# A change to a kernel

A Trainium2 kernel in raw Bass. Each change is traced through the code before it is run; then its result is given, and at the end why.

## The inputs

From the reference program:

~~~python
kernel_name = 'mk_adj_resnorm_d2_adj_r2_dfb6c8'
~~~

The reference program's inputs, by name, type and shape:

~~~text
x: float32 [128, 64, 384]
adj: float32 [128, 64, 64]
L0_gnn_wq: float32 [384, 384]
L0_gnn_bq: float32 [384]
L0_gnn_wk: float32 [384, 384]
L0_gnn_bk: float32 [384]
L0_gnn_wv: float32 [384, 384]
L0_gnn_bv: float32 [384]
L0_gnn_wo: float32 [384, 384]
L0_gnn_bo: float32 [384]
L0_gnn_w1: float32 [384, 1536]
L0_gnn_b1: float32 [1536]
L0_gnn_w2: float32 [1536, 384]
L0_gnn_b2: float32 [384]
L0_gnn_alpha1: float32 [384]
L0_gnn_gamma1: float32 [384]
L0_gnn_alpha2: float32 [384]
L0_gnn_gamma2: float32 [384]
L1_gnn_Wl: float32 [2, 384, 384]
L1_gnn_bl: float32 [2, 384]
L1_gnn_Ws: float32 [2, 384, 384]
L1_gnn_bs: float32 [2, 384]
L1_gnn_Wr: float32 [2, 384, 384]
L1_gnn_br: float32 [2, 384]
L1_gnn_ln_w: float32 [2, 384]
L1_gnn_ln_b: float32 [2, 384]
~~~

## The kernel

This version passes the check below. Parts that the changes do not touch are left out, as marked.

~~~python
from contextlib import ExitStack
import numpy as np
import concourse.bass as bass
from concourse import mybir
F32 = mybir.dt.float32
F32R = mybir.dt.float32r
ALU = mybir.AluOpType
ACT = mybir.ActivationFunctionType
AX_X = mybir.AxisListType.X
P = 128
GRAPHS, NODES, D = 128, 64, 384
TOKENS = GRAPHS * NODES
TILES = 2
STEP = TILES * P
STEPS = TOKENS // STEP
KC = D // P
HEADS = 8
DH = D // HEADS
FF = 1536
FC = FF // P
LAYERS = 2
QK_SCALE = float(DH) ** -0.5
U_SCALE = float(D) ** -0.5
RMS_EPS = 1e-6
NORM_EPS = 1e-5
CTX_EPS = 1e-12
# ... lines 27 to 34 stand in the diff
C_COLS = C_B1 + FC
R_BO, R_A1, R_G1, R_B2, R_A2, R_G2 = range(6)
class Signal:
    def __init__(self, sem, per_step=1, unit=1):
        self.sem, self.per_step, self.unit = sem, per_step, unit
    def prime(self, eng):
        eng.sem_inc(self.sem, self.per_step * self.unit)
    def wait(self, eng, step, k=None):
        k = self.per_step - 1 if k is None else k
        count = (step * self.per_step + (self.per_step + k + 1)) * self.unit
        if not isinstance(count, int) or count > 0:
            eng.wait_ge(self.sem, count)
def latest(j):
    return min(j + 1, STEPS - 1) if isinstance(j, int) else j + 1
def pipeline(eng, body):
    body(0, 0, None, None, 1)
    body(1, 1, 0, None, 2)
    with eng.Fori(2, STEPS - 1) as i:
        body(i, i, i - 1, i - 2, i + 1)
    body(STEPS - 1, STEPS - 1, STEPS - 2, STEPS - 3, None)
    body(STEPS, None, STEPS - 1, STEPS - 2, None)
    body(STEPS + 1, None, None, STEPS - 1, None)
def attention_block(nc, x, xT, adj, weights, cols, rows, ident, mid):
    ctx = ExitStack()
    with ctx:
        def sb(name, shape, dt=F32):
            return ctx.enter_context(nc.sbuf_tensor(name, shape, dt))
        def sig(name, per_step=1, unit=1):
            return Signal(ctx.enter_context(nc.semaphore("a_" + name)), per_step, unit)
# ... lines 64 to 66 left out
        w_lo = sb("w_lo", [P, WROWS, D], F32R)
        w1_hi = w_hi[:, W1:W2, :].rearrange("p (k c) d -> p k (c d)", k=KC)
        w1_lo = w_lo[:, W1:W2, :].rearrange("p (k c) d -> p k (c d)", k=KC)
        col = sb("col", [P, C_COLS])
        row = sb("row", [P, 6, D])
        idn = sb("idn", [P, P])
        half_power = sb("half_power", [P, TILES])
        x_in = sb("x_in", [P, TILES, D])
        xT_in = sb("xT_in", [P, KC, STEP])
        xT_hi = sb("xT_hi", [P, KC, STEP], F32R)
        xT_lo = sb("xT_lo", [P, KC, STEP], F32R)
        bias = sb("bias", [P, TILES, P])
        q_piece = sb("q_piece", [P, NPIECE, STEP])
        kT = sb("kT", [P, KC, STEP])
        v = sb("v", [P, TILES, D])
        prob = sb("prob", [P, TILES, HEADS, P])
        peak = sb("peak", [P, TILES, HEADS])
        shift = sb("shift", [P, TILES, HEADS])
        total = sb("total", [P, TILES, HEADS])
# ... lines 86 to 92 stand in the diff
        res2 = sb("res2", [P, TILES, D])
        x_gamma = sb("x_gamma", [P, TILES, D])
        squares = sb("squares", [P, TILES, D])
        power1 = sb("power1", [P, TILES])
        scale1 = sb("scale1", [P, TILES])
        power2 = sb("power2", [P, TILES])
        scale2 = sb("scale2", [P, TILES])
        stats = sb("stats", [P, TILES, 6])
        moments = sb("moments", [P, TILES, 2])
        rstd = sb("rstd", [P, TILES])
        offset = sb("offset", [P, TILES])
        normed = sb("normed", [P, TILES, D])
        x1T_hi = sb("x1T_hi", [P, KC, STEP], F32R)
        x1T_lo = sb("x1T_lo", [P, KC, STEP], F32R)
        tanh = sb("tanh", [P, 2, STEP])
        half = sb("half", [P, 2, STEP])
        gate = sb("gate", [P, 2, STEP])
        h_hi = sb("h_hi", [P, 3, STEP], F32R)
        h_lo = sb("h_lo", [P, 3, STEP], F32R)
        work = ctx.enter_context(nc.psum_tensor("work", [P, 4, 512], F32))
        hidden = ctx.enter_context(nc.psum_tensor("hidden", [P, 2, 512], F32))
        y = ctx.enter_context(nc.psum_tensor("y", [P, 2, 512], F32))
        def low(k, n):
            return work[:, k:k + (n + 511) // 512, :].rearrange("p b n -> p (b n)")[:, 0:n]
        stage = prob[:, :, :, :].rearrange("p t h n -> p t (h n)")
        piece_in = [sem("piece_in0"), sem("piece_in1")]
        const_in, consts = sem("const_in"), sem("consts")
        w_rounded, w_left = sem("w_rounded"), sem("w_left")
        passed_dve, passed_pool = sem("passed_dve"), sem("passed_pool")
# ... lines 122 to 128 stand in the diff
        q_ready = sig("q_ready", KC)
        k_ready = sig("k_ready", KC)
        v_ready = sig("v_ready", TILES)
        q_act = sig("q_act", 2)
        q_dve = sig("q_dve", 1)
        k_copied = sig("k_copied", KC)
        v_copied = sig("v_copied", TILES)
        s_ready = sig("s_ready", TILES)
        s_biased = sig("s_biased", 2 * TILES)
        s_peak = sig("s_peak", 2 * TILES)
        s_shift = sig("s_shift", TILES)
        s_exp = sig("s_exp", TILES)
        s_share = sig("s_share", TILES)
        p_scaled = sig("p_scaled", TILES)
        pT_ready = sig("pT_ready", TILES)
        pT_act = sig("pT_act", TILES)
        pT_dve = sig("pT_dve", TILES)
        c_ready = sig("c_ready", TILES)
        c_act = sig("c_act", TILES)
        c_dve = sig("c_dve", TILES)
        c_rounded = sig("c_rounded", KC)
        c_left = sig("c_left", KC)
# ... lines 151 to 185 left out
        def _(sp):
            for s in (x_loaded, xT_loaded, bias_loaded, ctx_moved, stored):
                s.prime(sp)
            sp.dma_start(col[:, :], cols).then_inc(const_in, 16)
            sp.dma_start(row[:, :, :], rows).then_inc(const_in, 16)
            sp.dma_start(idn[:, :], ident).then_inc(const_in, 16)
            def load_xT(n):
                xT_left.wait(sp, n - 1)
                sp.wait_ge(consts, 2)
                sp.dma_start(xT_in[:, :, :], xT.rearrange("(k p) n -> p k n", p=P)[:, :, bass.ts(n, STEP)])\
                    .then_inc(xT_loaded.sem, 16)
            def load_bias(a):
                s_biased.wait(sp, a - 1)
                sp.wait_ge(consts, 2)
                for g in range(2):
                    lanes = slice(g * NODES, (g + 1) * NODES)
                    sp.dma_start(bias[lanes, :, lanes],
# ... lines 203 to 205 left out
                if n >= 2:
                    sp.wait_ge(w_left, n - 1)
                sp.dma_start(stage[:, n % 2, 0:2 * D], weights[:, n * 2 * D:(n + 1) * 2 * D])\
                    .then_inc(piece_in[n % 2], 16)
            sp.wait_ge(consts, 2)
            load_xT(0)
            def body(i, a, f, e, n):
                if a is not None:
                    load_bias(a)
                if n is not None:
                    load_xT(n)
                if a is not None:
                    x_gamma_done.wait(sp, a - 1)
                    sp.wait_ge(consts, 2)
                    sp.dma_start(x_in[:, :, :], x.rearrange("(s t p) d -> s p t d", t=TILES, p=P)[a])\
                        .then_inc(x_loaded.sem, 16)
                if e is not None:
                    z_normed.wait(sp, e)
                    sp.wait_ge(consts, 2)
                    sp.dma_start(mid.rearrange("(s t p) d -> s p t d", t=TILES, p=P)[e], normed[:, :, :])\
                        .then_inc(stored.sem, 16)
# ... lines 227 to 237 stand in the diff
        def _(pe):
            for s in (q_ready, k_ready, v_ready, s_ready, pT_ready, c_ready, o_ready, x1T_ready,
                      h_ready, h_used):
                s.prime(pe)
            pe.wait_ge(w_left, WROWS // 2)
            pe.wait_ge(const_in, 48)
            def product(out, left, right, ks):
                terms = [(k, u, w) for k in ks for u, w in ((0, 0), (0, 1), (1, 0))]
                for n, (k, u, w) in enumerate(terms):
                    mm = pe.matmul(out, left[u](k), right[w](k), start=(n == 0), stop=(n == len(terms) - 1))
                return mm
            def rows_of(w, r):
                return (lambda k: w_hi[:, r + k, :], lambda k: w_lo[:, r + k, :])
            def qk_chunk(a, w, m, bank):
                return product(low(bank, STEP),
                               (lambda k: w_hi[:, w + k, m * P:(m + 1) * P], lambda k: w_lo[:, w + k, m * P:(m + 1) * P]),
                               (lambda k: xT_hi[:, k, :], lambda k: xT_lo[:, k, :]), range(KC))
            def queries_keys(a):
                xT_left.wait(pe, a)
                pT_act.wait(pe, a - 1)
                pT_dve.wait(pe, a - 1)
                for m in range(KC):
                    if m == 2:
                        c_act.wait(pe, a - 1)
                        c_dve.wait(pe, a - 1)
# ... lines 263 to 267 left out
            def transpose_x1(f, a):
                if a is not None:
                    v_copied.wait(pe, a)
                for t in range(TILES):
                    x1_done.wait(pe, f, t)
                    for k in range(KC):
                        mm = pe.transpose(low(0, KC * STEP)[:, k * STEP + t * P:k * STEP + (t + 1) * P],
# ... lines 275 to 283 left out
            def scores(a, f, t):
# ... lines 285 to 291 left out
                s = low(2, HEADS * P)
                for h in range(HEADS):
                    if t == 1 and h % 4 == 0:
                        s_biased.wait(pe, a, h // 4)
                    own = [j for j, (head, _) in enumerate(PIECES) if head == h]
                    for j in own:
                        mm = pe.matmul(s[:, h * P:(h + 1) * P], q_piece[:, j, t * P:(t + 1) * P],
                                       kT[:, PIECES[j][1], t * P:(t + 1) * P], start=(j == own[0]), stop=(j == own[-1]))
                mm.then_inc(s_ready.sem, 1)
            def transpose_probs(a, f, t):
# ... lines 302 to 309 left out
                for h in range(HEADS):
                    mm = pe.transpose(low(0, HEADS * P)[:, h * P:(h + 1) * P], prob[:, t, h, :], idn[:, :])
                mm.then_inc(pT_ready.sem, 1)
            def contexts(a, t):
# ... lines 314 to 317 left out
                for h in range(HEADS):
                    base = 64 * (h % 2)
                    mm = pe.matmul(work[base:base + DH, 2 + t, (h // 2) * P:(h // 2 + 1) * P],
                                   v[:, t, h * DH:(h + 1) * DH], probT[:, h, :], start=True, stop=True)
                mm.then_inc(c_ready.sem, 1)
            def hidden_chunk(f, c):
# ... lines 324 to 328 left out
                product(hidden[:, c % 2, 0:STEP],
# ... lines 330 to 341 left out
            def output(a, keys_too):
                c_rounded.wait(pe, a)
                c_left.wait(pe, a)
# ... lines 345 to 347 left out
                for t in range(TILES):
                    token_major(low(2 + t, D), ctxT_hi, ctxT_lo, t, WO).then_inc(o_ready.sem, 1)
# ... lines 350 to 380 left out
        def _(act):
            for s in (xT_rounded, q_act, s_exp, pT_act, c_act, c_rounded, sq1, x1T_rounded, h_tanh,
# ... lines 383 to 386 left out
            def round_xT(n):
                xT_loaded.wait(act, n)
                v_ready.wait(act, n - 1)
                act.activation(xT_hi[:, :, :], xT_in[:, :, :], ACT.Copy).then_inc(xT_rounded.sem, 1)
            def query_pieces(a, m):
                q_ready.wait(act, a, m)
                if m == 0:
                    s_ready.wait(act, a - 1)
                own = [j for j, (_, c) in enumerate(PIECES) if c == m]
                for j in own:
                    ins = act.activation(q_piece[:, j, :], low(m, STEP), ACT.Identity,
                                         bias=col[:, C_BQ + j:C_BQ + j + 1], scale=col[:, C_MASK + j:C_MASK + j + 1])
                ins.then_inc(q_act.sem, 1)
            def exps(a, t, heads):
                if heads[0] == 0:
                    s_shift.wait(act, a, t)
                for h in heads:
                    ins = act.activation(prob[:, t, h, :], prob[:, t, h, :], ACT.Exp,
                                         bias=shift[:, t, h:h + 1], accum_out=total[:, t, h:h + 1])
                if heads[-1] == HEADS - 1:
                    ins.then_inc(s_exp.sem, 1)
            def copy_probT(a, t):
                pT_ready.wait(act, a, t)
                c_ready.wait(act, a - 1 if t == 0 else a, 1 - t)
                act.activation(probT[:, 0:4, :], work[:, 0, :].rearrange("p (h n) -> p h n", n=P), ACT.Copy)\
# ... lines 412 to 425 stand in the diff
                other.wait(act, last, t)
                act.activation(squares[:, t, :], buf[:, t, :], ACT.Square, accum_out=power[:, t:t + 1])\
                    .then_inc(done.sem, 1)
            def round_x1T(f):
                x1T_ready.wait(act, f)
                h_ready.wait(act, f - 1)
                act.activation(x1T_hi[:, :, :].rearrange("p k n -> p (k n)"), low(0, KC * STEP), ACT.Copy)\
                    .then_inc(x1T_rounded.sem, 1)
            def tanh_chunk(f, c):
                h_ready.wait(act, f, c)
                h_gate.wait(act, f, c - 2)
                act.activation(tanh[:, c % 2, :], hidden[:, c % 2, 0:STEP], ACT.Tanh,
                               bias=col[:, C_B1 + c:C_B1 + c + 1], scale=0.5).then_inc(h_tanh.sem, 1)
            def round_chunk(f, c):
                h_gate.wait(act, f, c)
                h_used.wait(act, f, c - 3)
                act.activation(h_hi[:, c % 3, :], gate[:, c % 2, :], ACT.Copy).then_inc(h_rounded.sem, 1)
            def norm_out(e):
                z_offset.wait(act, e)
                stored.wait(act, e - 1)
                for t in range(TILES):
                    act.activation(normed[:, t, :], res2[:, t, :], ACT.Identity, bias=offset[:, t:t + 1],
                                   scale=rstd[:, t:t + 1]).then_inc(z_normed.sem, 1)
# ... lines 449 to 487 left out
        def _(dve):
            for s in (xT_left, q_dve, k_copied, v_copied, s_biased, s_peak, s_shift, s_share, pT_dve,
                      c_dve, c_left, o_added, x1_scaled, x1T_left, h_half, h_gate, y_added, z_scaled,
                      z_done, z_stats, z_moments):
                s.prime(dve)
            dve.memset(bias[:, :, :], FAR).then_inc(consts, 1)
            dve.memset(half_power[:, :], -0.5).then_inc(consts, 1)
            dve.wait_ge(const_in, 48)
            dve.tensor_tensor(col[:, C_BQ:C_BQ + NPIECE], col[:, C_BQ:C_BQ + NPIECE], col[:, C_MASK:C_MASK + NPIECE],
                              ALU.mult).then_inc(consts, 1)
            dve.tensor_scalar(col[:, C_B1:C_B1 + FC], col[:, C_B1:C_B1 + FC], 0.5, None, ALU.mult)\
# ... lines 499 to 513 left out
            def query_pieces(a, m):
                q_ready.wait(dve, a, m)
                s_ready.wait(dve, a - 1)
                own = [j for j, (_, c) in enumerate(PIECES) if c == m]
                for j in own:
                    ins = dve.tensor_scalar(q_piece[:, j, :], low(m, STEP), col[:, C_MASK + j:C_MASK + j + 1],
                                            col[:, C_BQ + j:C_BQ + j + 1], ALU.mult, ALU.add)
                ins.then_inc(q_dve.sem, 1)
            def keys(a, m):
# ... lines 523 to 525 left out
                dve.tensor_scalar(kT[:, m, :], low((3 + m) % 4, STEP), col[:, C_BK + m:C_BK + m + 1], None, ALU.add)\
# ... lines 527 to 531 left out
            def bias_scores(a, t):
                s_ready.wait(dve, a, t)
                bias_loaded.wait(dve, a)
                pT_ready.wait(dve, a - 1, t)
                for g in range(2):
                    heads = slice(4 * g, 4 * g + 4)
                    dve.scalar_tensor_tensor(out=prob[:, t, heads, :], in0=work[:, 2 + g, :].rearrange("p (h n) -> p h n", n=P),
                                             scalar=QK_SCALE, in1=bias[:, t, None, :].broadcast_to([P, 4, P]),
                                             op0=ALU.mult, op1=ALU.add).then_inc(s_biased.sem, 1)
            def softmax_peak(a, t, g):
                s_biased.wait(dve, a, 2 * t + g)
                heads = slice(4 * g, 4 * g + 4)
                dve.tensor_reduce(peak[:, t, heads], prob[:, t, heads, :], AX_X, ALU.max).then_inc(s_peak.sem, 1)
                if g == 1:
                    s_peak.wait(dve, a, 2 * t + 1)
                    dve.tensor_scalar(shift[:, t, :], peak[:, t, :], -1.0, None, ALU.mult).then_inc(s_shift.sem, 1)
            def softmax_share(a, t):
                s_exp.wait(dve, a, t)
                dve.reciprocal(share[:, t, :], total[:, t, :]).then_inc(s_share.sem, 1)
            def copy_probT(a, t):
                pT_ready.wait(dve, a, t)
                c_ready.wait(dve, a - 1 if t == 0 else a, 1 - t)
                dve.tensor_copy(probT[:, 4:8, :], work[:, 1, :].rearrange("p (h n) -> p h n", n=P))\
# ... lines 555 to 568 stand in the diff
                o_ready.wait(dve, f, t)
                res1_started.wait(dve, f)
                dve.tensor_tensor(res1[:, t, :], low(2 + t, D), res1[:, t, :], ALU.add).then_inc(o_added.sem, 1)
            def scale_x1(f, t):
                rms1.wait(dve, f, t)
                dve.scalar_tensor_tensor(out=res1[:, t, :], in0=res1[:, t, :], scalar=scale1[:, t:t + 1],
                                         in1=row[:, R_A1, :], op0=ALU.mult, op1=ALU.mult).then_inc(x1_scaled.sem, 1)
            def left_x1T(f):
                x1T_rounded.wait(dve, f)
                h_ready.wait(dve, f - 1)
                dve.tensor_tensor(x1T_lo[:, :, :].rearrange("p k n -> p (k n)"), low(0, KC * STEP),
                                  x1T_hi[:, :, :].rearrange("p k n -> p (k n)").bitcast(F32), ALU.subtract)\
                    .then_inc(x1T_left.sem, 1)
            def gate_chunk(f, c):
                h_tanh.wait(dve, f, c)
                dve.tensor_scalar(half[:, c % 2, :], hidden[:, c % 2, 0:STEP], 0.5, col[:, C_B1 + c:C_B1 + c + 1],
                                  ALU.mult, ALU.add).then_inc(h_half.sem, 1)
                h_half.wait(dve, f, c)
                h_rounded.wait(dve, f, c - 2)
# ... lines 588 to 665 left out
        def _(pool):
# ... lines 667 to 671 left out
            def rms(f, t, done, power, scale, mean, ready):
                done.wait(pool, f, t)
# ... lines 674 to 677 left out
                pool.tensor_tensor(scale[:, t:t + 1], power[:, t:t + 1], half_power[:, 0:1], ALU.pow)\
# ... lines 679 to 715 left out
            def scale_probs(a, t):
                s_share.wait(pool, a, t)
                pool.tensor_tensor(prob[:, t, :, :], prob[:, t, :, :],
                                   share[:, t, :, None].broadcast_to([P, HEADS, P]), ALU.mult).then_inc(p_scaled.sem, 1)
# ... lines 720 to 750 left out
def graph_block(nc, mid, adj, weights, cols, rows, ident, masks, out):
    ctx = ExitStack()
    with ctx:
        def sb(name, shape, dt=F32):
            return ctx.enter_context(nc.sbuf_tensor("g_" + name, shape, dt))
        def sem(name):
            return ctx.enter_context(nc.semaphore("g_" + name))
        def sig(name, per_step=1, unit=1):
            return Signal(sem(name), per_step, unit)
# ... lines 760 to 763 left out
        col = sb("col", [P, 2 * KC])
# ... lines 765 to 772 left out
        hT = both(sb, "hT", [P, KC, STEP])
        hT_hi = both(sb, "hT_hi", [P, KC, STEP], F32R)
        hT_lo = both(sb, "hT_lo", [P, KC, STEP], F32R)
# ... lines 776 to 800 left out
        banks = ctx.enter_context(nc.psum_tensor("g_banks", [P, 8, 512], F32))
        wide = banks[:, 0:2, :].rearrange("p b n -> p (b n)")[:, 0:KC * STEP]
# ... lines 803 to 811 left out
        hT_copied = both(sig, "hT_copied")
        hT_rounded = both(sig, "hT_rounded")
        hT_left = both(sig, "hT_left")
        u_ready = both(sig, "u_ready")
        u_masked = both(sig, "u_masked")
        u_peak = both(sig, "u_peak")
        u_shift = both(sig, "u_shift")
        u_exp = both(sig, "u_exp")
        u_kept = both(sig, "u_kept")
        u_sum = both(sig, "u_sum")
        u_share = both(sig, "u_share")
        u_sided = both(sig, "u_sided")
        sT_ready = both(sig, "sT_ready")
        sT_rounded = both(sig, "sT_rounded")
        sT_left = both(sig, "sT_left")
        prod_ready = both(sig, "prod_ready", 6)
        prod_biased = both(sig, "prod_biased", 6)
        side_rounded = both(sig, "side_rounded", 4)
# ... lines 830 to 838 left out
        c_normed = both(sig, "c_normed")
# ... lines 840 to 848 left out
        def _(sp):
            for s in (m_loaded, res_loaded, *near_loaded, stored):
                s.prime(sp)
            sp.dma_start(col[:, :], cols).then_inc(const_in, 16)
# ... lines 853 to 862 left out
            def load_near(l, j):
                u_kept[l].wait(sp, j - 1)
# ... lines 865 to 878 left out
                    load_near(1, a)
                if n is not None:
                    load_m(n)
                if e is not None:
                    g_summed.wait(sp, e - 1)
                    sp.wait_ge(consts, 3)
                    sp.dma_start(m_res[:, :, :], in_steps[e]).then_inc(res_loaded.sem, 16)
                    g_normed.wait(sp, e)
                    sp.wait_ge(consts, 3)
                    sp.dma_start(out_steps[e], result[:, :, :]).then_inc(stored.sem, 16)
            pipeline(sp, body)
            stored.wait(sp, STEPS - 1)
        @block.tensor
        def _(pe):
            for pair in (hT_ready, u_ready, sT_ready, prod_ready, c_ready):
                for s in pair:
                    s.prime(pe)
            pe.wait_ge(w_left, G_ROWS // 2)
            pe.wait_ge(const_in, 64)
# ... lines 898 to 907 stand in the diff
                        mm = pe.transpose(wide[:, k * STEP + t * P:k * STEP + (t + 1) * P], src[:, t, k * P:(k + 1) * P],
                                          idn[:, :])
                mm.then_inc(hT_ready[l].sem, 1)
            def scores(l, j):
                hT_copied[l].wait(pe, j)
                (sT_left[1] if l == 0 else u_masked[0]).wait(pe, j - 2 if l == 0 else latest(j))
                for t in range(TILES):
                    tokens = slice(t * P, (t + 1) * P)
                    for k in range(KC):
                        mm = pe.matmul(banks[:, 2, tokens], hT[l][:, k, tokens], hT[l][:, k, tokens],
                                       start=(k == 0), stop=(k == KC - 1))
                mm.then_inc(u_ready[l].sem, 1)
            def products(l, j, first, end):
                hT_left[l].wait(pe, j)
                for n in range(first, end):
                    t, m = n // MATS, n % MATS
                    if n >= 3:
                        prod_biased[l].wait(pe, j, n - 3)
                    elif l == 0:
                        prod_biased[1].wait(pe, j - 2, n + 3)
                    else:
                        prod_biased[0].wait(pe, latest(j), n + 3)
                    r = (l * MATS + m) * KC
                    terms = [(k, x, w) for k in range(KC) for x, w in
                             ((hT_hi[l], w_hi), (hT_hi[l], w_lo), (hT_lo[l], w_hi))]
# ... lines 933 to 935 left out
                    mm.then_inc(prod_ready[l].sem, 1)
            def transpose_sides(l, j):
                u_sided[l].wait(pe, j)
                (u_masked[1] if l == 0 else sT_left[0]).wait(pe, j - 1 if l == 0 else latest(j))
                if l == 0:
                    u_masked[0].wait(pe, j)
# ... lines 942 to 946 left out
            def contexts(l, j):
                sT_left[l].wait(pe, j)
                for t in range(TILES):
                    side_left[l].wait(pe, j, 2 * t + 1)
                    c_summed[1 - l].wait(pe, j - 2 if l == 0 else latest(j), t)
# ... lines 952 to 961 left out
                    products(0, a, 0, 4)
                if f is not None:
                    transpose_input(1, f)
                if a is not None:
                    products(0, a, 4, 6)
                if f is not None:
                    scores(1, f)
                    products(1, f, 0, 3)
                if a is not None:
                    transpose_sides(0, a)
                if f is not None:
                    products(1, f, 3, 6)
                    transpose_sides(1, f)
                if a is not None:
                    contexts(0, a)
                if n is not None:
                    transpose_input(0, n)
                if f is not None:
                    contexts(1, f)
# ... lines 981 to 987 stand in the diff
            act.wait_ge(const_in, 64)
            def copy_input(l, j):
# ... lines 990 to 1003 stand in the diff
                    ins = act.activation(att[l][:, t, :], att[l][:, t, :], ACT.Exp, bias=shift[l][:, t:t + 1],
                                         accum_out=total[l][:, t:t + 1])
                ins.then_inc(u_exp[l].sem, 1)
            def round_sides(l, j):
                sT_ready[l].wait(act, j)
                c_ready[l].wait(act, j - 1)
                act.activation(sT_hi[l][:, :, :, :].rearrange("p t s n -> p (t s n)"), banks[:, 2, :], ACT.Copy)\
                    .then_inc(sT_rounded[l].sem, 1)
            def round_products(l, j, first, end):
                for n in range(first, end):
                    t, s = n // 2, n % 2
                    prod_biased[l].wait(act, j, t * MATS + s)
                    c_ready[l].wait(act, j - 1, t)
                    act.activation(side_hi[l][:, t, s, :], side[l][:, s, :], ACT.Copy).then_inc(side_rounded[l].sem, 1)
            def norm_context(l, j):
                c_offset[l].wait(act, j)
                if l == 0:
                    hT_ready[1].wait(act, j - 1)
                else:
                    g_summed.wait(act, j - 1)
                for t in range(TILES):
                    ins = act.activation(normed[l][:, t, :], acc[l][:, t, :], ACT.Identity,
                                         bias=offset[l][:, t:t + 1], scale=rstd[l][:, t:t + 1])
                ins.then_inc(c_normed[l].sem, 1)
            def last_norm(e):
                g_offset.wait(act, e)
                stored.wait(act, e - 1)
                for t in range(TILES):
                    ins = act.activation(result[:, t, :], last[:, t, :], ACT.Identity,
                                         bias=f_offset[:, t:t + 1], scale=f_rstd[:, t:t + 1])
                ins.then_inc(g_normed.sem, 1)
# ... lines 1035 to 1039 left out
                if f is not None:
                    copy_input(1, f)
                if a is not None:
                    round_products(0, a, 2, 4)
                if f is not None:
                    exps(1, f)
                    round_products(1, f, 0, 2)
                if a is not None:
                    round_sides(0, a)
                if f is not None:
                    round_products(1, f, 2, 4)
                    round_sides(1, f)
                if n is not None:
                    copy_input(0, n)
                if a is not None:
                    norm_context(0, a)
                if f is not None:
                    norm_context(1, f)
                if e is not None:
                    last_norm(e)
# ... lines 1060 to 1066 stand in the diff
            for s in (g_summed, g_stats, g_moments):
                s.prime(dve)
            dve.memset(near[0][:, :, :], 0.0).then_inc(consts, 1)
            dve.memset(near[1][:, :, :], 0.0).then_inc(consts, 1)
            dve.memset(half_power[:, :], -0.5).then_inc(consts, 1)
            for n in range(G_ROWS // 2):
                src = stage[:, n % 2, :].rearrange("p (r d) -> p r d", d=D)
                piece = slice(2 * n, 2 * n + 2)
                dve.wait_ge(piece_in[n % 2], 16 * (n // 2 + 1))
                dve.tensor_copy(w_hi[:, piece, :], src).then_inc(w_rounded, 1)
                dve.wait_ge(w_rounded, n + 1)
# ... lines 1078 to 1087 stand in the diff
                                         scalar=U_SCALE, in1=mask[:, M_FAR:M_FAR + 1, :].broadcast_to([P, TILES, P]),
                                         op0=ALU.mult, op1=ALU.add).then_inc(u_masked[l].sem, 1)
                u_masked[l].wait(dve, j)
                dve.tensor_reduce(peak[l][:, :], att[l][:, :, :], AX_X, ALU.max).then_inc(u_peak[l].sem, 1)
                u_peak[l].wait(dve, j)
                dve.tensor_scalar(shift[l][:, :], peak[l][:, :], -1.0, None, ALU.mult).then_inc(u_shift[l].sem, 1)
            def attention(l, j):
                u_exp[l].wait(dve, j)
                near_loaded[l].wait(dve, j)
                for t in range(TILES):
                    ins = dve.scalar_tensor_tensor(out=att[l][:, t, :], in0=att[l][:, t, :], scalar=1.0,
                                                   in1=near[l][:, t, :], op0=ALU.mult, op1=ALU.mult,
                                                   accum_out=kept[l][:, t:t + 1])
                ins.then_inc(u_kept[l].sem, 1)
                u_kept[l].wait(dve, j)
                dve.scalar_tensor_tensor(out=total[l][:, :], in0=total[l][:, :], scalar=1e-10, in1=kept[l][:, :],
                                         op0=ALU.mult, op1=ALU.add).then_inc(u_sum[l].sem, 1)
                u_sum[l].wait(dve, j)
                dve.reciprocal(share[l][:, :], total[l][:, :]).then_inc(u_share[l].sem, 1)
                u_share[l].wait(dve, j)
                sT_ready[l].wait(dve, j - 1)
                for t in range(TILES):
                    for s in range(MATS):
                        ins = dve.scalar_tensor_tensor(out=sided[l][:, t, s, :], in0=att[l][:, t, :],
# ... lines 1112 to 1114 left out
                ins.then_inc(u_sided[l].sem, 1)
            def add_biases(l, j, first, end):
                for n in range(first, end):
                    t, m = n // MATS, n % MATS
                    prod_ready[l].wait(dve, j, n)
                    if m == ITSELF:
                        c_normed[l].wait(dve, j - 1)
                        dst = acc[l][:, t, :]
                    else:
                        side_left[l].wait(dve, j if t else j - 1, m if t else 2 + m)
                        side_rounded[l].wait(dve, j if t else j - 1, m if t else 2 + m)
                        dst = side[l][:, m, :]
                    dve.tensor_tensor(dst, banks[:, 3 + n % 3, 0:D], row[:, R_BIAS + l * MATS + m, :], ALU.add)\
                        .then_inc(prod_biased[l].sem, 1)
            def left_sides(l, j):
                sT_rounded[l].wait(dve, j)
                c_ready[l].wait(dve, j - 1)
                dve.tensor_tensor(sT_lo[l][:, :, :, :].rearrange("p t s n -> p (t s n)"), banks[:, 2, :],
                                  sT_hi[l][:, :, :, :].rearrange("p t s n -> p (t s n)").bitcast(F32), ALU.subtract)\
                    .then_inc(sT_left[l].sem, 1)
            def sum_context(l, j):
                for t in range(TILES):
                    c_ready[l].wait(dve, j, t)
                    prod_biased[l].wait(dve, j)
                    u_sided[l].wait(dve, j)
# ... lines 1140 to 1143 left out
                for t in range(TILES):
                    c_summed[l].wait(dve, j, t)
                    dve.bn_stats(stats[l][:, t, :], acc[l][:, t, :]).then_inc(c_stats[l].sem, 1)
                for t in range(TILES):
                    c_stats[l].wait(dve, j, t)
                    dve.sem_inc(passed_dve, 1)
                    dve.bn_aggr(moments[l][:, t, :], stats[l][:, t, :]).then_inc(c_moments[l].sem, 1)
            def last_sum(e):
                g_shifted.wait(dve, e)
                res_loaded.wait(dve, e)
                g_normed.wait(dve, e - 1)
                dve.scalar_tensor_tensor(out=last[:, :, :], in0=normed[1][:, :, :], scalar=0.0, in1=m_res[:, :, :],
                                         op0=ALU.max, op1=ALU.add).then_inc(g_summed.sem, 1)
                g_summed.wait(dve, e)
                for t in range(TILES):
                    ins = dve.bn_stats(f_stats[:, t, :], last[:, t, :])
                ins.then_inc(g_stats.sem, 1)
                g_stats.wait(dve, e)
                dve.sem_inc(passed_dve, 1)
# ... lines 1163 to 1177 stand in the diff
                    mask_scores(1, f)
                    add_biases(1, f, 0, 2)
                    attention(1, f)
                    add_biases(1, f, 2, 4)
                if a is not None:
                    left_sides(0, a)
                if f is not None:
                    add_biases(1, f, 4, 6)
# ... lines 1186 to 1193 stand in the diff
                    last_sum(e)
                if f is not None:
                    sum_context(1, f)
                    context_moments(1, f)
            pipeline(dve, body)
        @block.gpsimd
        def _(pool):
            for pair in (hT_left, side_left, c_var, c_rstd, c_prod, c_offset):
                for s in pair:
                    s.prime(pool)
            for s in (g_scaled, g_shifted, g_var, g_rstd, g_prod, g_offset):
                s.prime(pool)
            pool.wait_ge(const_in, 64)
            pool.wait_ge(consts, 3)
            def left_input(l, j):
                hT_rounded[l].wait(pool, j)
                prod_ready[l].wait(pool, j - 1)
                pool.tensor_tensor(hT_lo[l][:, :, :], hT[l][:, :, :], hT_hi[l][:, :, :].bitcast(F32), ALU.subtract)\
                    .then_inc(hT_left[l].sem, 1)
            def left_products(l, j, first, end):
                for n in range(first, end):
                    t, s = n // 2, n % 2
                    side_rounded[l].wait(pool, j, n)
# ... lines 1217 to 1219 left out
            def norm_terms(j, ready, mom, eps, rstd_, offset_, used, var, root, prod, done):
# ... lines 1221 to 1230 left out
                pool.tensor_scalar(offset_[:, :], offset_[:, :], -1.0, None, ALU.mult).then_inc(done.sem, 1)
            def norm_layer(l, j):
                norm_terms(j, c_moments[l], moments[l], CTX_EPS, rstd[l], offset[l], c_normed[l],
                           c_var[l], c_rstd[l], c_prod[l], c_offset[l])
            def affine(e):
                c_normed[1].wait(pool, e)
# ... lines 1237 to 1262 left out
def build(nc, a, out):
    mid = nc.dram_tensor("mid", (TOKENS, D), F32, kind="Internal").ap()
    attention_block(nc, a["x"], a["xT"], a["adj"], a["weights0"], a["cols0"], a["rows0"], a["ident"], mid)
    graph_block(nc, mid, a["adj"], a["weights1"], a["cols1"], a["rows1"], a["ident"], a["masks"], out)
def lay_out(inputs):
    v = {k: np.asarray(a) for k, a in inputs.items()}
    def chunks(w):
        return w.reshape(-1, P, w.shape[1]).transpose(1, 0, 2).reshape(P, -1)
    def columns(b):
        return b.reshape(-1, P).T
    x = v["x"].reshape(TOKENS, D)
    l0 = {k[7:]: a for k, a in v.items() if k.startswith("L0_gnn_")}
    l1 = {k[7:]: a for k, a in v.items() if k.startswith("L1_gnn_")}
    feature = [c * P + np.arange(P) for _, c in PIECES]
    piece_mask = np.stack([(f // DH == h) for (h, _), f in zip(PIECES, feature)], 1).astype(np.float32)
    node = np.arange(P)
    graph = node // NODES
    same = graph[:, None] == graph[None, :]
    masks = np.stack([np.where(same, 0.0, FAR), same & (node[None, :] > node[:, None]),
                      same & (node[None, :] < node[:, None]), node[None, :] == node[:, None]], 1).astype(np.float32)
    mats = [l1[w][l].T for l in range(LAYERS) for w in ("Wl", "Wr", "Ws")]
    out = {
# ... lines 1285 to 1293 stand in the diff
        "cols1": np.concatenate([columns(l1["ln_w"][0]), columns(l1["ln_b"][0])], 1),
        "rows1": np.broadcast_to(np.stack([l1[b][l] for l in range(LAYERS) for b in ("bl", "br", "bs")]
                                          + [l1["ln_w"][1], l1["ln_b"][1]]), (P, 8, D)),
        "ident": np.eye(P, dtype=np.float32),
        "masks": masks,
    }
    return {k: np.ascontiguousarray(a) for k, a in out.items()}
def kernel(**inputs):
    import concourse.bacc as bacc
    from concourse.bass_utils import run_bass_kernel_spmd
    arrays = lay_out(inputs)
    nc = bacc.Bacc("TRN2", target_bir_lowering=False, num_devices=1)
    aps = {k: nc.dram_tensor(f"in_{k}", a.shape, F32, kind="ExternalInput").ap() for k, a in arrays.items()}
    out = nc.dram_tensor("out_0", (TOKENS, D), F32, kind="ExternalOutput").ap()
    build(nc, aps, out)
    r = run_bass_kernel_spmd(nc, [{f"in_{k}": a for k, a in arrays.items()}], core_ids=[0])
    return r.results[0]["out_0"].reshape(GRAPHS, NODES, D)
~~~

## The check

Each version is built for the chip and then run in the instruction-level simulator with its race detector on. The run must end, and the outputs must be finite and agree with the reference within bounds. A version can fail by a data race, a semaphore race, a deadlock, NaN or inf, wrong values, a read of memory that it has not written, or a refusal by the build. The simulator fills memory that was never written with NaN and refuses most reads of bytes that still belong to an earlier tile. The race detector takes semaphore waits and drains, with what follows from them, as order. Queue order serves between TensorE's matmuls and transposes, except in the row-tile case below; on another engine it does not order a compute instruction's write after an earlier compute instruction's read, whatever the distance. It also counts as data races, when nothing orders them, two engines on one PSUM bank and 32-partition quadrant, reads included; two matmuls from different row tiles of one tiling mode into one bank and quadrant; and two Pool instructions in which different Q7 cores both read or both write the same 16 partitions, the cores being counted from each operand's start partition. A wait on an engine's compute instruction covers its earlier compute instructions. Most reads of SBUF or PSUM bytes last written under another tensor's name are refused, padding included.

## Change 1, to the kernel above

~~~diff
--- before.py
+++ after.py
@@ -27,8 +27,10 @@
 FAR = -3.0e38
 PIECES = [(h, c) for c in range(KC) for h in range(HEADS) if h * DH < (c + 1) * P and (h + 1) * DH > c * P]
 NPIECE = len(PIECES)
-RUNS = [(h, max(c * P - h * DH, 0), c, max(h * DH - c * P, 0),
-         min((c + 1) * P, (h + 1) * DH) - max(c * P, h * DH)) for h, c in PIECES]
+HALF = P // 2
+GAP = HALF - DH
+CTX_FEATURE = np.array([[(2 * k + s) * DH + r if r < DH else (HEADS - 2 + s) * DH + GAP * k + r - DH
+                         for s in range(2) for r in range(HALF)] for k in range(KC)])
 WQ, WK, WV, WO, W1, W2 = 0, KC, 2 * KC, 3 * KC, 4 * KC, 4 * KC + KC * FF // D
 WROWS = W2 + FC
 C_MASK, C_BQ, C_BK, C_BV, C_B1 = 0, NPIECE, 2 * NPIECE, 2 * NPIECE + KC, 2 * NPIECE + 2 * KC
@@ -86,7 +88,6 @@
         share = sb("share", [P, TILES, HEADS])
         probT = sb("probT", [P, HEADS, P])
         headsT = sb("headsT", [P, HEADS // 2, STEP])
-        ctxT = sb("ctxT", [P, KC, STEP])
         ctxT_hi = sb("ctxT_hi", [P, KC, STEP], F32R)
         ctxT_lo = sb("ctxT_lo", [P, KC, STEP], F32R)
         res1 = sb("res1", [P, TILES, D])
@@ -122,7 +123,7 @@
         x_loaded = sig("x_loaded", 1, 16)
         xT_loaded = sig("xT_loaded", 1, 16)
         bias_loaded = sig("bias_loaded", 2, 16)
-        ctx_moved = sig("ctx_moved", len(RUNS), 16)
+        ctx_moved = sig("ctx_moved", 2 * KC, 16)
         stored = sig("stored", 1, 16)
         xT_rounded = sig("xT_rounded")
         xT_left = sig("xT_left")
@@ -227,11 +228,10 @@
                 if a is not None:
                     c_act.wait(sp, a)
                     c_dve.wait(sp, a)
-                    c_left.wait(sp, a - 1)
-                    for h, r0, c, p0, m in RUNS:
-                        base = 64 * (h % 2) + r0
-                        sp.dma_start(ctxT[p0:p0 + m, c, :], headsT[base:base + m, h // 2, :])\
-                            .then_inc(ctx_moved.sem, 16)
+                    for top in (0, HALF):
+                        for k in range(KC):
+                            sp.dma_start(headsT[top + DH:top + HALF, k, :],
+                                         headsT[top + GAP * k:top + GAP * (k + 1), KC, :]).then_inc(ctx_moved.sem, 16)
             pipeline(sp, body)
             stored.wait(sp, STEPS - 1)
         @block.tensor
@@ -412,14 +412,15 @@
                     .then_inc(pT_act.sem, 1)
             def copy_heads(a, t):
                 c_ready.wait(act, a, t)
-                ctx_moved.wait(act, a - 1)
+                c_rounded.wait(act, a - 1)
+                c_left.wait(act, a - 1)
                 act.activation(headsT[0:DH, :, t * P:(t + 1) * P],
                                work[0:DH, 2 + t, :].rearrange("p (h n) -> p h n", n=P), ACT.Copy).then_inc(c_act.sem, 1)
             def round_ctx(a):
                 ctx_moved.wait(act, a)
                 o_ready.wait(act, a - 1)
                 for k in range(KC):
-                    act.activation(ctxT_hi[:, k, :], ctxT[:, k, :], ACT.Identity, bias=col[:, C_BV + k:C_BV + k + 1])\
+                    act.activation(ctxT_hi[:, k, :], headsT[:, k, :], ACT.Identity, bias=col[:, C_BV + k:C_BV + k + 1])\
                         .then_inc(c_rounded.sem, 1)
             def square_sums(added, t, f, buf, power, done, other, last):
                 added.wait(act, f, t)
@@ -555,14 +556,14 @@
                     .then_inc(pT_dve.sem, 1)
             def copy_heads(a, t):
                 c_ready.wait(dve, a, t)
-                ctx_moved.wait(dve, a - 1)
+                c_left.wait(dve, a - 1)
                 dve.tensor_copy(headsT[64:64 + DH, :, t * P:(t + 1) * P],
                                 work[64:64 + DH, 2 + t, :].rearrange("p (h n) -> p h n", n=P)).then_inc(c_dve.sem, 1)
             def left_ctx(a):
                 o_ready.wait(dve, a - 1)
                 for k in range(KC):
                     c_rounded.wait(dve, a, k)
-                    dve.scalar_tensor_tensor(out=ctxT_lo[:, k, :], in0=ctxT[:, k, :], scalar=col[:, C_BV + k:C_BV + k + 1],
+                    dve.scalar_tensor_tensor(out=ctxT_lo[:, k, :], in0=headsT[:, k, :], scalar=col[:, C_BV + k:C_BV + k + 1],
                                              in1=ctxT_hi[:, k, :].bitcast(F32), op0=ALU.add, op1=ALU.subtract)\
                         .then_inc(c_left.sem, 1)
             def add_output(f, t):
@@ -898,10 +899,10 @@
             def transpose_input(l, j):
                 if l == 0:
                     m_loaded.wait(pe, j)
-                    hT_copied[1].wait(pe, j - 2)
+                    hT_rounded[1].wait(pe, j - 2)
                 else:
                     c_normed[0].wait(pe, j)
-                    hT_copied[0].wait(pe, latest(j))
+                    hT_rounded[0].wait(pe, latest(j))
                 src = m_in if l == 0 else normed[0]
                 for t in range(TILES):
                     for k in range(KC):
@@ -981,7 +982,7 @@
             pipeline(pe, body)
         @block.scalar
         def _(act):
-            for pair in (hT_copied, u_exp, sT_rounded, side_rounded, c_normed):
+            for pair in (hT_copied, hT_rounded, u_exp, sT_rounded, side_rounded, c_normed):
                 for s in pair:
                     s.prime(act)
             g_normed.prime(act)
@@ -990,14 +991,15 @@
                 hT_ready[l].wait(act, j)
                 hT_left[l].wait(act, j - 1)
                 u_ready[l].wait(act, j - 1)
-                if l == 0:
-                    act.activation(hT[0][:, :, :].rearrange("p k n -> p (k n)"), wide, ACT.Copy)\
-                        .then_inc(hT_copied[0].sem, 1)
-                else:
-                    for k in range(KC):
-                        ins = act.activation(hT[1][:, k, :], wide[:, k * STEP:(k + 1) * STEP], ACT.Relu,
-                                             bias=col[:, KC + k:KC + k + 1], scale=col[:, k:k + 1])
-                    ins.then_inc(hT_copied[1].sem, 1)
+                prod_ready[l].wait(act, j - 1)
+                for dst, done in ((hT[l], hT_copied[l]), (hT_hi[l], hT_rounded[l])):
+                    if l == 0:
+                        ins = act.activation(dst[:, :, :].rearrange("p k n -> p (k n)"), wide, ACT.Copy)
+                    else:
+                        for k in range(KC):
+                            ins = act.activation(dst[:, k, :], wide[:, k * STEP:(k + 1) * STEP], ACT.Relu,
+                                                 bias=col[:, KC + k:KC + k + 1], scale=col[:, k:k + 1])
+                    ins.then_inc(done.sem, 1)
             def exps(l, j):
                 u_shift[l].wait(act, j)
                 for t in range(TILES):
@@ -1060,7 +1062,7 @@
             pipeline(act, body)
         @block.vector
         def _(dve):
-            for pair in (hT_rounded, u_masked, u_peak, u_shift, u_kept, u_sum, u_share, u_sided, sT_left,
+            for pair in (u_masked, u_peak, u_shift, u_kept, u_sum, u_share, u_sided, sT_left,
                          prod_biased, c_summed, c_stats, c_moments):
                 for s in pair:
                     s.prime(dve)
@@ -1078,10 +1080,6 @@
                 dve.tensor_tensor(w_lo[:, piece, :], src, w_hi[:, piece, :].bitcast(F32), ALU.subtract)\
                     .then_inc(w_left, 1)
             dve.wait_ge(const_in, 64)
-            def round_input(l, j):
-                hT_copied[l].wait(dve, j)
-                prod_ready[l].wait(dve, j - 1)
-                dve.tensor_copy(hT_hi[l][:, :, :], hT[l][:, :, :]).then_inc(hT_rounded[l].sem, 1)
             def mask_scores(l, j):
                 u_ready[l].wait(dve, j)
                 dve.scalar_tensor_tensor(out=att[l][:, :, :], in0=banks[:, 2, 0:STEP].rearrange("p (t n) -> p t n", t=TILES),
@@ -1163,15 +1161,12 @@
                 for t in range(TILES):
                     ins = dve.bn_aggr(f_moments[:, t, :], f_stats[:, t, :])
                 ins.then_inc(g_moments.sem, 1)
-            round_input(0, 0)
             def body(i, a, f, e, n):
                 if a is not None:
                     mask_scores(0, a)
                     add_biases(0, a, 0, 2)
                     attention(0, a)
                     add_biases(0, a, 2, 4)
-                if f is not None:
-                    round_input(1, f)
                 if a is not None:
                     add_biases(0, a, 4, 6)
                 if f is not None:
@@ -1186,8 +1181,6 @@
                     left_sides(1, f)
                 if a is not None:
                     sum_context(0, a)
-                if n is not None:
-                    round_input(0, n)
                 if a is not None:
                     context_moments(0, a)
                 if e is not None:
@@ -1285,9 +1278,10 @@
         "x": x,
         "xT": x.T,
         "adj": v["adj"].reshape(TOKENS, NODES),
-        "weights0": np.concatenate([chunks(l0[w]) for w in ("wq", "wk", "wv", "wo", "w1", "w2")], 1),
+        "weights0": np.concatenate([chunks(l0["wo"][CTX_FEATURE.ravel()] if w == "wo" else l0[w])
+                                    for w in ("wq", "wk", "wv", "wo", "w1", "w2")], 1),
         "cols0": np.concatenate([piece_mask, np.stack([l0["bq"][f] for f in feature], 1)]
-                                + [columns(l0[b]) for b in ("bk", "bv", "b1")], 1),
+                                + [columns(l0["bk"]), l0["bv"][CTX_FEATURE].T, columns(l0["b1"])], 1),
         "rows0": np.broadcast_to(np.stack([l0[b] for b in ("bo", "alpha1", "gamma1", "b2", "alpha2", "gamma2")]),
                                  (P, 6, D)),
         "weights1": np.concatenate([chunks(w) for w in mats], 1),
~~~

### Trace

1. The diff, hunk by hunk.
 - Constants: `RUNS` goes; `HALF`, `GAP` and `CTX_FEATURE` arrive.
 - `ctxT` is no longer allocated.
 - `ctx_moved` gets per_step `2 * KC`.
 - SP: six DMAs inside `headsT` replace the moves into `ctxT`; the `c_left` wait goes.
 - ACT `copy_heads` waits `c_rounded` and `c_left` of a-1 instead of `ctx_moved`; `round_ctx` reads `headsT`.
 - DVE `copy_heads` waits `c_left`; `left_ctx` reads `headsT`.
 - PE `transpose_input` waits `hT_rounded` instead of `hT_copied`.
 - ACT primes `hT_rounded`; `copy_input` writes both `hT` and `hT_hi`.
 - DVE drops that prime, `round_input` and its three calls.
 - `lay_out` permutes the rows of `wo` and the entries of `bv`.

2. Constants: DH = 48, HALF = 64, GAP = 16, KC = 3. Head h sits in `headsT` at group h // 2 and base 64 * (h % 2). Group 0 therefore holds heads 0 and 1, and group 3 holds heads 6 and 7, on partitions 0:48 and 64:112. The new DMA for top = 0, k = 1 copies `headsT[16:32, 3, :]` to `headsT[48:64, 1, :]`; for top = 64, k = 2 it copies `headsT[96:112, 3, :]` to `headsT[112:128, 2, :]`. Sources cover 0:48 and 64:112 of group 3, all written by the head copies. Destinations fill exactly the four-by-16 row gaps left in groups 0 to 2, so every byte read by `headsT[:, k, :]` has a writer.

3. Does `CTX_FEATURE` name the same features? Chunk k, side s, row r < 48 gives (2k+s)*48+r, which is head 2k+s. For r = 48 to 63 it gives (6+s)*48 + 16k + r - 48, rows 16k to 16k+15 of head 6+s. For k = 1, s = 0, r = 48 that is 288 + 16 = 304, head 6 row 16, matching the DMA from partition 16. The array is [3, 128] and names each of the 384 features once. `chunks` puts row k*128+p at partition p of chunk k, and `l0["bv"][CTX_FEATURE].T` is [128, 3]. Weights, bias and context agree.

4. Counts for `ctx_moved`: six DMAs of 16 add 96 per step, and the prime adds 6 * 16 = 96. The full wait for step 0 is (0 + 6 + 5 + 1) * 16 = 192, reached only after all six land. Can step a+1 DMAs feed the wait for step a? They follow `c_act.wait(sp, a+1)`, and ACT reaches that copy only past `c_rounded.wait(act, a)`, which follows `ctx_moved.wait(act, a)`. The count cannot be filled early. The Trainium skill's DMA page says only the full increment of 16 means that the data landed, and the sum is waited at its total.

5. Write-after-read on `headsT`. ACT `copy_heads(a, t)` overwrites 0:48 of all groups. Old readers are `round_ctx(a-1)`, `left_ctx(a-1)` and the DMAs reading group 3. `c_rounded.wait(act, a - 1)` covers the first, `c_left.wait(act, a - 1)` the second, and the DMAs were waited on ACT before `round_ctx(a-1)`. DVE waits only `c_left`. Does that reach ACT reads and DMAs? Each `left_ctx` iteration waits `c_rounded.wait(dve, a, k)`, through k = 2, and those increments come after ACT saw `ctx_moved`. Both are covered. Its own prior reads are covered by `c_left` itself.

6. The DMA writes into 48:64 and 112:128. SP has lost `c_left.wait(sp, a - 1)`. Earlier readers of those rows are the rounding and remainder of a-1; `c_act.wait(sp, a)` can pass only after ACT waited both. The six DMAs neither overlap one another's destinations nor read a destination, since sources are in group 3. For the read side, `round_ctx(a)` waits `ctx_moved`, whose DMAs follow both `c_act` and `c_dve`, so rows from both engines and the DMAs are ready. `left_ctx` inherits that through `c_rounded`.

7. Prologue for these waits: `c_left.wait(act, -1)` asks for -3 + (3 + 2 + 1) = 3, and DVE primes 3. `c_rounded` is likewise primed by ACT with 3. Could the new waits hang, if `round_ctx(a-1)` were issued after `copy_heads(a)`? The call order is in left-out lines. The printed parameter names all use step a, and `output` of a step uses PSUM banks 2 and up, which the next step's scores and contexts also use. Nothing printed makes a cycle; a small uncertainty stays.

8. `copy_input` and the shared `wide` banks 0 and 1. ACT first produces `hT[l]` and signals `hT_copied`, then reads `wide` again for `hT_hi[l]` and signals `hT_rounded`. PE may not overwrite between the two: `transpose_input` now waits `hT_rounded` of the other layer, so the second read is included. For l = 1, f = 0 in trip 1, latest(0) = 1, and step 1 was copied at the end of trip 0. In the last useful trip f = STEPS-1 and `latest` clamps to STEPS-1, already produced. For l = 0, n waits layer 1 step n-2 = f, produced earlier in that ACT trip.

9. `hT_hi` writes against readers: PE products of j-1 are covered by `prod_ready[l].wait(act, j - 1)`, all six; Pool's read by `hT_left[l].wait(act, j - 1)`. `hT` is also guarded by `u_ready`. Pool `left_input(j)` waits `hT_rounded`, a later ACT instruction than the `hT` copy, so both operands are visible. F32R output from an activation on PSUM stores the rounding, and `hT_lo` subtracts from a value computed by the same function, so hi plus lo stays consistent.

10. Does the added `prod_ready` wait block ACT? `copy_input(0, n)` needs `products(0, a, 4, 6)`. PE issues these before `scores(1, f)`; they need biases 1 and 2 of step a, which DVE adds early with its `side_left` and `side_rounded` waits on the previous step. `copy_input(1, f)` needs products of f-1, complete by work in the previous trip. Nothing in either chain needs the instruction that waits.

11. What went with DVE's removed waits? Did `hT_copied` also order DVE's own rewrites? `acc` and, through Pool, `moments` and `stats` are covered by `c_normed[l].wait(dve, j - 1)` in `add_biases`. `peak` and `shift` are covered by `u_exp`, `att` and `share` by `u_sided[l].wait(dve, j)` in `sum_context`, `kept` by `u_sum`, `last` by `g_normed` and `g_stats`. Each has a remaining wait. No `hT_rounded` producer remains on DVE, and the prime moved with it to ACT.

12. Weighing: no fault follows from the printed lines. The riskiest new access is ACT's second read of `wide`, closed by `hT_rounded[0].wait(pe, latest(j))` and its layer 1 counterpart; next is the DMA into `headsT`, closed by ACT's two waits ahead of `c_act`. The remaining doubt is the left-out call order in the attention block. The forecast is a pass.

Verdict before the run: it passes the check (chance of passing: 88 in 100).

### Result

The version passed the check.

## Why change 1 passed

A near version was refused by the build:

~~~text
AssertionError: Cannot rearrange SBTensorHandle or PSumTensorHandle across different partitions
  line 186, in attention_block: @block.sync
  line 237, in _: pipeline(sp, body)
  line 52, in pipeline: body(0, 0, None, None, 1)
  line 235, in body: headsT[top:top + DH, KC, t * P:(t + 1) * P].rearrange("(g r) n -> r g n", g=KC))\
~~~

From that version to this one:

~~~diff
--- before.py
+++ after.py
@@ -124,5 +124,5 @@
         xT_loaded = sig("xT_loaded", 1, 16)
         bias_loaded = sig("bias_loaded", 2, 16)
-        ctx_moved = sig("ctx_moved", 2 * TILES, 16)
+        ctx_moved = sig("ctx_moved", 2 * KC, 16)
         stored = sig("stored", 1, 16)
         xT_rounded = sig("xT_rounded")
@@ -227,12 +227,10 @@
                         .then_inc(stored.sem, 16)
                 if a is not None:
-                    for t in range(TILES):
-                        c_act.wait(sp, a, t)
-                        c_dve.wait(sp, a, t)
-                        for half_ in range(2):
-                            top = half_ * HALF
-                            sp.dma_start(headsT[top + DH:top + HALF, 0:KC, t * P:(t + 1) * P],
-                                         headsT[top:top + DH, KC, t * P:(t + 1) * P].rearrange("(g r) n -> r g n", g=KC))\
-                                .then_inc(ctx_moved.sem, 16)
+                    c_act.wait(sp, a)
+                    c_dve.wait(sp, a)
+                    for top in (0, HALF):
+                        for k in range(KC):
+                            sp.dma_start(headsT[top + DH:top + HALF, k, :],
+                                         headsT[top + GAP * k:top + GAP * (k + 1), KC, :]).then_inc(ctx_moved.sem, 16)
             pipeline(sp, body)
             stored.wait(sp, STEPS - 1)
~~~

The place most likely to break is the move that spreads group 3 of `headsT`, heads 6 and 7, into the gap rows of groups 0 to 2. In each half the source is 48 partitions, to be read as three blocks of 16.

The near version took them in one DMA per half and tile: `headsT[top:top + DH, KC, t * P:(t + 1) * P].rearrange("(g r) n -> r g n", g=KC)`. That puts g, a step of 16 partitions, in a later dimension. The message refuses it: "Cannot rearrange SBTensorHandle or PSumTensorHandle across different partitions", raised from that line of the SP body. The rule applied is the builder's. The Trainium skill's DMA page gives the reason: the DGE takes the partition from dim 0 only, and the blocking belongs in separate DMAs.

This version does so. `headsT[top + GAP * k:top + GAP * (k + 1), KC, :]` is a plain slice of 16 partitions, as is its destination, with k counted in Python. Two halves by three k make six DMAs, and `ctx_moved = sig("ctx_moved", 2 * KC, 16)` counts six; the near version had `2 * TILES`, four. So step 0 waits for 96 primed plus 96 earned, 192.

Both DMA sides are then ordered: `c_act.wait(sp, a)` and `c_dve.wait(sp, a)` before them, `ctx_moved.wait(act, a)` after.

On a chip. No chip run of this version is shown, and a pass in the simulator leaves that open.

The trace in hindsight. The forecast was right. Steps 2, 4 and 6 decided it: contiguous 16-partition slices, six counted DMAs, ordered readers and writers. None asked whether a partition split would be legal, the point the near run exposes.

Step 2 is false in "four-by-16 row gaps": two gaps in each of three groups make six.

Step 10 is false in saying biases 1 and 2 come "early with its side_left and side_rounded waits". Only sides 0 and 1 are rounded, so product 2 is `ITSELF`; it takes `c_normed[l].wait(dve, j - 1)` and follows `attention(0, a)`, which waits `u_exp`.

Steps 7 and 10 rested partly on left-out call order; the pass settles, for the simulator, that none of the added waits hangs.

To carry over. When a DMA inside SBUF regroups rows, check that each operand takes its partitions from one plain slice in dim 0; if blocks are split into separate DMAs, recount the semaphore's per-step total.
